# A change to a kernel

A Trainium2 kernel in raw Bass. Each change is traced through the code before it is run; then its result is given, and at the end why.

## The inputs

The reference program's inputs, by name, type and shape:

~~~text
L0_attn_hidden_states: float32 [4, 512, 512]
L0_attn_wq: float32 [512, 512]
L0_attn_bq: float32 [512]
L0_attn_wk: float32 [512, 512]
L0_attn_bk: float32 [512]
L0_attn_wv: float32 [512, 512]
L0_attn_bv: float32 [512]
L0_attn_wl: float32 [512, 512]
L0_attn_bl: float32 [512]
L0_ffn_w1: float32 [1376, 512]
L0_ffn_w2: float32 [1376, 512]
L0_ffn_w3: float32 [512, 1376]
~~~

## The kernel

This version passes the check below. Parts that the changes do not touch are left out, as marked.

~~~python
from contextlib import ExitStack
import numpy as np
import concourse.bass as bass
from concourse import mybir
F32 = mybir.dt.float32
F32R = mybir.dt.float32r
BF16 = mybir.dt.bfloat16
ALU = mybir.AluOpType
ACT = mybir.ActivationFunctionType
AX = mybir.AxisListType
P = 128
NF4 = np.array([-1.0, -0.6961928009986877, -0.5250730514526367, -0.39491748809814453,
# ... lines 13 to 16 left out
BOUNDS = (NF4[:-1] + NF4[1:]) * np.float32(0.5)
LEVELS = len(BOUNDS)
QBLOCK = 64
EPS = 1e-5
TINY = 1.2e-38
STEEP = float(2.0 ** 64)
# ... lines 23 to 25 left out
def layer_kernel(nc, x, wq, bq, wk, bk, wv, bv, w1, w2, w3, out):
    B, S, E = x.shape
    T = B * S
    KC = E // P
    H, D = 32, 16
    HID = w1.shape[0]
    NJ = -(-HID // P)
    HLAST = HID - (NJ - 1) * P
    Q4 = 4
    BK, TB = 512, 256
    NBK, NHB = T // BK, T // TB
    TI, GI = TB // Q4, 16
    NG = TI // GI
    GG = NHB * NG
    DV = D + 1
    MV = Q4 * DV
# ... lines 42 to 44 left out
    TS = TB + 16
    GROUPS = [range(0, 4), range(4, 8), range(8, NJ)]
    NJG = 4
    STEPS = [(g, b, j) for g in range(len(GROUPS)) for b in range(NBK) for j in GROUPS[g]]
    NS = len(STEPS)
    BLOCK_OF = [g * NBK + b for g, b, _ in STEPS]
    LAST_STEP = [max(s for s in range(NS) if BLOCK_OF[s] == n) for n in range(3 * NBK)]
    FIRST_STEP = [min(s for s in range(NS) if BLOCK_OF[s] == n) for n in range(3 * NBK)]
    def rows_of(j):
        return HLAST if j == NJ - 1 else P
    UNITS = []
    for g, js in enumerate(GROUPS):
        UNITS += [("w", g, j) for j in js] + [("t", g, t) for t in range(2)]
    NU = len(UNITS)
    NU0 = len(GROUPS[0]) + 2
    def valid(g):
        return min(HID, P * (GROUPS[g][-1] + 1)) - P * GROUPS[g][0]
    def even_width(g):
        return -(-valid(g) // QBLOCK) * QBLOCK
    def odd_width(g):
        return -(-(valid(g) + QBLOCK // 2) // QBLOCK) * QBLOCK
    def width(u):
        kind, g, _ = UNITS[u]
        return 2 * E if kind == "w" else even_width(g) + odd_width(g)
    def parts_of(u):
        kind, _, j = UNITS[u]
        return rows_of(j) if kind == "w" else P
# ... lines 72 to 90 stand in the diff
            TURNS += [("w", 1, c) for c in range(KC)] + [("w", 2, c) for c in range(KC)]
# ... lines 92 to 125 stand in the diff
    HIGH = {key: n for n, key in enumerate(k for k in TURNS if k[0] != "ct")}
    with ExitStack() as both, ExitStack() as proj, ExitStack() as att:
        def sb(name, shape, dt, stack=both):
            return stack.enter_context(nc.sbuf_tensor(name, shape, dt))
        def sem(name):
            return both.enter_context(nc.semaphore(name))
        def bank(name, n):
            return both.enter_context(nc.psum_tensor(name, [P, n, 512], F32))
        ident = sb("ident", [P, P], F32)
        bias = sb("bias", [P, 3, KC], F32)
# ... lines 136 to 142 left out
        crec = sb("crec", [P, 2, 7 * Q4], F32)
        smax = sb("smax", [P, 2, GI], F32)
        nf_max = sb("nf_max", [P, 2, NBMAX], F32)
        nf_den = sb("nf_den", [P, NBMAX], F32)
# ... lines 147 to 163 stand in the diff
        stacks = (st_0, st_1)
        ctx = sb("ctx", [MV, H, P], F32, att)
        prob = sb("prob", [P, 2, GI, H], F32, att)
# ... lines 167 to 181 stand in the diff
        ps_p = bank("ps_p", 4)
        s_ident = sem("s_ident")
        s_const = sem("s_const")
        s_vzero = sem("s_vzero")
        s_pad = sem("s_pad")
        s_x = [sem(f"s_xin{b}") for b in range(NBK)]
        s_w = [sem(f"s_win{i}") for i in range(3)]
        s_bias = sem("s_bias")
        s_tr = sem("s_tr")
        s_th = sem("s_th")
        s_tl = sem("s_tl")
        s_proj = sem("s_proj")
        s_qh = sem("s_qh")
        s_qr = sem("s_qr")
# ... lines 196 to 206 stand in the diff
        s_exp = sem("s_exp")
        s_probT = sem("s_probT")
        s_pv = sem("s_pv")
        s_ctx = sem("s_ctx")
        s_crec = sem("s_crec")
        s_y = sem("s_y")
# ... lines 213 to 222 left out
        s_nrec = sem("s_nrec")
        s_nnorm = sem("s_nnorm")
# ... lines 225 to 230 stand in the diff
        s_silu = sem("s_silu")
        s_hid = sem("s_hid")
# ... lines 233 to 235 left out
        s_sum = sem("s_sum")
# ... lines 237 to 244 left out
        def wait(eng, s, value):
            if value > 0:
                eng.wait_ge(s, value)
# ... lines 248 to 258 stand in the diff
        def slot_of(i, part):
            return part if i == 0 else 2 - part
        def psum_free(eng, tau):
            b, k = divmod(tau, 3 * KC)
            if k < 2 * KC:
                eng.wait_ge(s_qr, 2 * KC * b + k + 1)
            else:
                eng.wait_ge(s_vev, KC * b + k - 2 * KC + 1)
        def down_over(eng, step):
            n = BLOCK_OF[step]
            if step == LAST_STEP[n]:
                eng.wait_ge(s_sum, Q4 * (n + 1))
            else:
# ... lines 272 to 283 stand in the diff
            kind, u, s = key
            kind, g, k = UNITS[u]
            src = turn_bank(("f", u, s))
            if kind == "w":
                jj, rows = k - GROUPS[g][0], rows_of(k)
                src = src.rearrange("p (c h) -> p c h", c=KC)[:, :, 0:rows]
                return src, [t[:, s, :, jj * P:jj * P + rows] for t in f1[g % 2]]
            js = GROUPS[g][2 * s:2 * s + 2]
            rows, n = rows_of(js[-1]), len(js)
            src = src.rearrange("h (j r p) -> h j r p", j=2, r=2)[0:rows, 0:n]
            dst = [t[0:rows, 2 * s:2 * s + n, TB * k:TB * k + TB].rearrange("h j (p r) -> h j r p", r=2)
                   for t in f3[g % 2]]
            if n == 1:
                src, dst = src[:, 0], [d[:, 0] for d in dst]
            return src, dst
        def cols(b, e=None):
            return slice(Q4 * b, Q4 * b + Q4)
        block = both.enter_context(nc.Block())
        @block.sync
        def _(sp):
            loaded = [0]
            def load_x(b):
                for e in range(2):
# ... lines 307 to 318 stand in the diff
                    return
                loaded[0] += 1
                kind, g, k = UNITS[u]
                wait(sp, s_ny, LEVELS * (u - 1))
                if kind == "w":
                    for w in range(2):
                        sp.dma_start(nf_w[0:parts_of(u), u % 2, E * w:E * w + E],
                                     (w1, w2)[w][P * k:P * k + parts_of(u), :]).then_inc(s_nld[u % 2], 16)
                else:
                    rows = w3_pairs[P * k:P * k + P]
                    first, n, odd = P * GROUPS[g][0], even_width(g), odd_width(g)
                    sp.dma_start(nf_w[:, u % 2, 0:n], rows[:, first:first + n]).then_inc(s_nld[u % 2], 16)
                    first += HID - QBLOCK // 2
                    sp.dma_start(nf_w[:, u % 2, n:n + odd], rows[:, first:first + odd]).then_inc(s_nld[u % 2], 16)
            def levels(n, state=[0]):
# ... lines 334 to 339 stand in the diff
                for first, n in runs:
                    sp.dma_start(stack[row:row + D * n].rearrange("r h t -> r (h t)"),
                                 qk_d[i, hb, first * E:(first + n) * E].rearrange("(r h) t -> r (h t)", h=H)
                                 ).then_inc(s_ld, 16)
# ... lines 344 to 362 stand in the diff
            for tau in range(3 * KC * NBK + 1):
                b, k = divmod(tau - 1, 3 * KC)
                if tau and k < 2 * KC:
                    i, m = divmod(k, KC)
                    n = 2 * KC * b + k
# ... lines 368 to 386 stand in the diff
            sp.wait_ge(s_vzero, 1 + Q4)
            load_v(0)
            load_stack(0, 1)
# ... lines 390 to 405 stand in the diff
                    sp.dma_start(x1_d[b, :, :, c], x1_st[:, c % 2].bitcast(F32)).then_inc(s_stx[c % 2], 16)
            def load_x1(n):
                if n == 0:
                    sp.wait_ge(s_score, GG)
                elif n == 1:
                    sp.wait_ge(s_tr, TURN[("ct", NBK - 1, len(HEADS) - 1)] + 1)
                else:
                    sp.wait_ge(s_up, LAST_STEP[n - 2] + 1)
                x1_stored(sp, n % NBK)
                sp.dma_start(x1_hl[n % 2][:].bitcast(F32), x1_d[n % NBK]).then_inc(s_ldx[n % 2], 16)
            def store_out(b, q):
                sp.wait_ge(s_o, Q4 * b + q + 1)
                for e in range(2):
                    t0 = BK * b + TB * e + TI * q
                    sp.dma_start(of[t0:t0 + TI, :], part[TI * e:TI * e + TI, Q4 * b + q]).then_inc(s_out, 16)
            load_x1(0)
# ... lines 422 to 428 stand in the diff
                        sp.wait_ge(s_tl, TURN[key] + 1)
                        sp.dma_start(x1_d[bb, :, :, c], x1_st[:, c % 2].bitcast(F32)).then_inc(s_stx[c % 2], 16)
# ... lines 431 to 438 left out
            sp.wait_ge(s_out, 16 * 2 * Q4 * NBK)
        @block.gpsimd
        def _(pool):
            pool.memset(qk_p[:, :, :, BK:], 0.0).then_inc(s_pad, 1)
            pool.memset(ident[:], 0.0).then_inc(s_ident, 1)
            pool.wait_ge(s_ident, 1)
            pool.affine_select(out=ident[:], in_=ident[:], compare_op=ALU.not_equal, fill=1.0, base=0,
                               pattern=[[-1, P]], channel_multiplier=1).then_inc(s_ident, 1)
            for i in range(LEVELS):
# ... lines 448 to 457 stand in the diff
                pool.tensor_tensor(rstd[:], ve[:], half_neg[:], ALU.pow).then_inc(s_rstd, 1)
            for n in range(Q4 * NBK):
                q = n % Q4
                pool.wait_ge(s_ve2, n + 1)
                wait(pool, s_o, n - Q4 + 1)
                pool.tensor_tensor(rstd[:, q:q + 1], ve[:, q:q + 1], half_neg[:, 0:1], ALU.pow).then_inc(s_rstd2, 1)
        @block.scalar
        def _(act):
            level = [0]
            def steep(n):
                for at in range(level[0], min(level[0] + n, LEVELS * NU)):
# ... lines 469 to 473 left out
                    act.activation(nf_y[0:p, at % NY, 0:w], nf_w[0:p, u % 2, 0:w], ACT.Identity,
                                   bias=bound_b[0:p, i:i + 1], scale=STEEP).then_inc(s_ny, 1)
                level[0] = min(level[0] + n, LEVELS * NU)
            def high(key):
                act.wait_ge(s_tr, TURN[key] + 1)
                kind, k, c = key
                if kind == "w":
                    dst, src = w_hl[k][:, 0, c], turn_bank(key)
                elif kind == "x":
                    if k >= 2:
                        act.wait_ge(s_proj, 3 * KC * (k - 1))
                    dst, src = x_hl[k % 2][:, 0, c], turn_bank(key)
                elif kind == "xt":
                    wait(act, s_stx[c % 2], 16 * (2 * k + c // 2))
                    dst, src = x1_st[:, c % 2, 0], turn_bank(key)
                else:
                    src, dst = turn_shape(key)
                    dst = dst[0]
                    g = UNITS[k][1]
                    if g == 0:
                        act.wait_ge(s_score, GG)
                    elif g == 1:
                        x1_stored(act, NBK - 1)
                    else:
                        down_over(act, NBK * NJG - 1)
                act.activation(dst, src, ACT.Copy).then_inc(s_th, 1)
            def part_high(n):
                b, k = divmod(n, 2 * KC)
# ... lines 502 to 520 stand in the diff
                act.activation(prob[:, G % 2], prob[:, G % 2], ACT.Exp, scale=1.0 / float(np.sqrt(np.float32(D)))
                               ).then_inc(s_exp, 1)
            def context(G):
                hb, g = divmod(G, NG)
                b, e = divmod(hb, 2)
                act.wait_ge(s_pv, G + 1)
                if e == 0 and g == 0 and b:
# ... lines 528 to 534 stand in the diff
                for q in range(Q4):
                    t = part[:, Q4 * b + q]
                    act.activation(t, t, ACT.Identity, bias=nmr[:, q:q + 1], scale=rstd[:, q:q + 1]
                                   ).then_inc(s_x1, 1)
            def norm_2(b, q):
# ... lines 540 to 550 stand in the diff
                i, m = divmod(k, KC)
                if b == 0 and i < 2:
                    high(("w", i + 1, m))
# ... lines 554 to 560 left out
                else:
                    if m == 0:
                        part_middle(2 * KC * b + 2 * KC - 1)
# ... lines 564 to 584 stand in the diff
                g, b, j = STEPS[s]
                rows = rows_of(j)
                act.wait_ge(s_gate, s + 1)
                if s == 0:
                    act.wait_ge(s_y, len(HEADS) * NBK)
                wait(act, s_hl, s - 1)
                act.activation(silu[0:rows, s % 2], ps_s[0:rows, 0], ACT.Silu).then_inc(s_silu, 1)
# ... lines 592 to 605 left out
        def _(pe):
# ... lines 607 to 610 left out
            def turn(key):
                n = TURN[key]
                wait(pe, s_tl, n - 1)
                kind, k, c = key
                dst = turn_bank(key)
                if kind == "w":
                    pe.wait_ge(s_w[k], 16 * Q4)
                    for m in range(KC):
                        t = pe.transpose(dst[:, m * P:(m + 1) * P], wst[:, k % 2, m, c * P:(c + 1) * P], ident[:])
                elif kind == "x":
                    pe.wait_ge(s_x[k], 32)
                    for q in range(Q4):
                        t = pe.transpose(dst.rearrange("p (e q i) -> p e q i", e=2, q=Q4)[:, :, q],
                                         part[:, Q4 * k + q, c * P:(c + 1) * P], ident[:])
                elif kind == "ct":
                    pe.wait_ge(s_ctx, 2 * NG * (k + 1))
                    for a, h in enumerate(HEADS[c]):
                        t = pe.transpose(dst[:, a * MV:(a + 1) * MV], ctx[:, h], ident[0:MV, 0:MV])
                elif kind == "xt":
                    pe.wait_ge(s_x1, Q4 * (k + 1))
                    for q in range(Q4):
# ... lines 632 to 651 stand in the diff
                i, m = divmod(k, KC)
                if tau >= 3:
                    psum_free(pe, tau - 3)
                if k == 0:
                    pe.wait_ge(s_th, HIGH[("x", b, KC - 1)] + 1)
                    pe.wait_ge(s_tl, TURN[("x", b, KC - 1)] + 1)
                if b == 0 and m == 0:
                    pe.wait_ge(s_th, HIGH[("w", i, KC - 1)] + 1)
                    pe.wait_ge(s_tl, TURN[("w", i, KC - 1)] + 1)
# ... lines 661 to 665 left out
            def scores(G):
                hb, g = divmod(G, NG)
                if g == 0:
                    pe.wait_ge(s_ldq[hb % 2], 16 * 3 * (hb // 2 + 1))
                    pe.wait_ge(s_ldk[hb % 2], 16 * 3 * (hb // 2 + 1))
                wait(pe, s_ssub, G - 1)
                q_st, k_st = stacks[hb % 2]
                for i in range(GI):
                    for q in range(Q4):
                        s = q * TI + g * GI + i
                        t = pe.matmul(ps_s[32 * q:32 * q + 32, G % 2, i * H:(i + 1) * H],
                                      q_st[:, :, s], k_st[:, :, s], start=True, stop=True)
# ... lines 678 to 691 stand in the diff
                g, b, j = STEPS[s]
                n, jj, rows = BLOCK_OF[s], j - GROUPS[g][0], rows_of(j)
                if s == FIRST_STEP[n]:
                    pe.wait_ge(s_ldx[n % 2], 16 * (n // 2 + 1))
                if b == 0:
                    last = ("f", UNITS.index(("w", g, j)), 1)
                    pe.wait_ge(s_th, HIGH[last] + 1)
                    pe.wait_ge(s_tl, TURN[last] + 1)
# ... lines 700 to 709 left out
            def down(s):
                g, b, j = STEPS[s]
                n, jj, rows = BLOCK_OF[s], j - GROUPS[g][0], rows_of(j)
# ... lines 713 to 735 left out
            for tau in range(3 * KC * NBK):
                b, k = divmod(tau, 3 * KC)
                i, m = divmod(k, KC)
                if b == 0 and i < 2:
                    turn(("w", i + 1, m))
                elif b + 1 < NBK and i == 2:
                    turn(("x", b + 1, m))
# ... lines 743 to 751 stand in the diff
                    turn(key)
            values(GG - 2)
            for key in TAIL_1:
# ... lines 755 to 770 left out
        def _(dve):
# ... lines 772 to 782 left out
            def reciprocal(u):
                p, nb = parts_of(u), width(u) // QBLOCK
                dve.wait_ge(s_nden, u + 1)
                dve.reciprocal(nf_rec[0:p, 0:nb], nf_den[0:p, 0:nb]).then_inc(s_nrec, 1)
            def normalise(u):
                p, w = parts_of(u), width(u)
                dve.wait_ge(s_nrec, u + 1)
                v = blocks(nf_w[0:p, u % 2, 0:w])
                dve.tensor_tensor(v, v, nf_rec[0:p, 0:w // QBLOCK].unsqueeze(2).to_broadcast(
                    [p, w // QBLOCK, QBLOCK]), ALU.mult).then_inc(s_nnorm, 1)
# ... lines 793 to 799 stand in the diff
            def lift(n):
# ... lines 801 to 811 stand in the diff
                        dve.wait_ge(s_nacc, at)
                        dve.scalar_tensor_tensor(out=acc, in0=y, scalar=float(NF4[i + 1]), in1=acc,
# ... lines 814 to 819 left out
            def low(key):
                dve.wait_ge(s_th, HIGH[key] + 1)
                kind, k, c = key
                src = turn_bank(key)
# ... lines 824 to 831 left out
                dve.tensor_tensor(lo, src, hi.bitcast(F32), ALU.subtract).then_inc(s_tl, 1)
            def part_rest(n):
                b, k = divmod(n, 2 * KC)
# ... lines 835 to 846 stand in the diff
            def highest(G):
                dve.wait_ge(s_score, G + 1)
# ... lines 849 to 853 left out
            def swap(G):
                dve.wait_ge(s_exp, G + 1)
# ... lines 856 to 876 stand in the diff
                    dve.bn_stats(st6[:, q], part[:, Q4 * b + q]).then_inc(s_bn, 1)
                for q in range(Q4):
                    dve.wait_ge(s_bn, Q4 * b + q + 1)
                    dve.bn_aggr(mv[:, q], st6[:, q]).then_inc(s_mv, 1)
                dve.wait_ge(s_mv, Q4 * (b + 1))
                dve.tensor_scalar(ve[:], mv[:, :, 1], EPS, None, ALU.add).then_inc(s_ve, 1)
            def mean_shift(b):
                dve.wait_ge(s_rstd, b + 1)
                dve.scalar_tensor_tensor(out=nmr[:], in0=mv[:, :, 0], scalar=-1.0, in1=rstd[:],
                                         op0=ALU.mult, op1=ALU.mult).then_inc(s_nmr, 1)
# ... lines 887 to 908 left out
            for G in range(GG):
                highest(G)
                if G:
                    swap(G - 1)
                else:
# ... lines 914 to 932 stand in the diff
            mean_shift(NBK - 1)
            for key in TAIL_3[2:]:
                low(key)
            def drain(n):
                b = n % NBK
                for q in range(Q4):
                    dve.wait_ge(s_sum, Q4 * n + q + 1)
                    t = part[:, Q4 * b + q]
                    dve.tensor_tensor(t, ps_p[:, q], t, ALU.add).then_inc(s_drain, 1)
# ... lines 942 to 956 left out
            for s in range(NS):
                g, b, j = STEPS[s]
                n, rows = BLOCK_OF[s], rows_of(j)
# ... lines 960 to 975 left out
def kernel(**inputs):
# ... lines 977 to 980 left out
    for name in _INS:
        a = np.ascontiguousarray(inputs[name])
        arrays[f"in_{name}"] = a
        args.append(nc.dram_tensor(f"in_{name}", a.shape, mybir.dt.from_np(a.dtype), kind="ExternalInput").ap())
    shape = inputs["L0_attn_hidden_states"].shape
    args.append(nc.dram_tensor("out_0", shape, F32, kind="ExternalOutput").ap())
# ... lines 987 to 989 left out
~~~

## The check

Each version is built for the chip and then run in the instruction-level simulator with its race detector on. The run must end, and the outputs must be finite and agree with the reference within bounds. A version can fail by a data race, a semaphore race, a deadlock, NaN or inf, wrong values, a read of memory that it has not written, or a refusal by the build. The simulator fills memory that was never written with NaN and refuses most reads of bytes that still belong to an earlier tile. The race detector takes semaphore waits and drains, with what follows from them, as order. Queue order serves between TensorE's matmuls and transposes, except in the row-tile case below; on another engine it does not order a compute instruction's write after an earlier compute instruction's read, whatever the distance. It also counts as data races, when nothing orders them, two engines on one PSUM bank and 32-partition quadrant, reads included; two matmuls from different row tiles of one tiling mode into one bank and quadrant; and two Pool instructions in which different Q7 cores both read or both write the same 16 partitions, the cores being counted from each operand's start partition. A wait on an engine's compute instruction covers its earlier compute instructions. Most reads of SBUF or PSUM bytes last written under another tensor's name are refused, padding included.

## Change 1, to the kernel above

~~~diff
--- before.py
+++ after.py
@@ -72,19 +72,21 @@
     WMAX = max(width(u) for u in range(NU))
     NBMAX = WMAX // QBLOCK
     NY = 3
+    NQK, NV, NPV = 6, 4, 4
+    TV = TI + 8
     xf = x.rearrange("b s e -> (b s) e")
     of = out.rearrange("b s e -> (b s) e")
     w3_pairs = w3.rearrange("(r two) h -> r (two h)", two=2)
     qk_d = nc.dram_tensor("qk_parts", [2, NHB, 3 * E, TS], BF16, kind="Internal").ap()
     v_d = nc.dram_tensor("v_blocks", [NHB, E, TB], F32, kind="Internal").ap()
+    dq_d = nc.dram_tensor("dequantised", [NU, P, WMAX], F32, kind="Internal").ap()
     x1_d = nc.dram_tensor("x1_parts", [NBK, P, 2, KC, BK], F32, kind="Internal").ap()
-    LV_P = [1, 1, 1, 1, 1, 1, 1, 1, 1, 2, 1, 2] * NBK
-    LV_P[:4] = [0] * 4
+    LV_P = [1, 1, 1, 1, 1, 1, 1, 1, 1, 2, 2, 2] * NBK
+    LV_P[:4] = [0, 1, 1, 1]
     LV_A = [2] * GG
-    LV_F = [(2, 2)] * (8 * NJG) + [(0, 0)] * (NS - 8 * NJG)
-    LV_F[:2] = [(0, 2)] * 2
-    LV_F[2] = (0, 4)
-    LV_F[4:20] = [(2, 3)] * 16
+    for b in range(NBK - 1):
+        LV_A[8 * b + 10:8 * b + 13] = [1, 1, 1]
+    LV_F = [(2, 3)] * (8 * NJG) + [(0, 0)] * (NS - 8 * NJG)
     TURNS = [("w", 0, c) for c in range(KC)] + [("x", 0, c) for c in range(KC)]
     for b in range(NBK):
         if b == 0:
@@ -92,34 +94,43 @@
         if b + 1 < NBK:
             TURNS += [("x", b + 1, c) for c in range(KC)]
     HEADS = [range(0, 7), range(7, 14), range(14, 21), range(21, 28), range(28, 32)]
-    CT_AT = {8 * b + 10: b for b in range(NBK - 1)}
-    XT_AT = {8 * b + 13 + k: [("xt", b, 2 * k), ("xt", b, 2 * k + 1)] for b in range(NBK - 1) for k in range(2)}
+    CT_AT, XT_AT, MOMENTS_AT, NORM_AT, F_AT = {}, {}, {}, {}, {}
+    for b in range(NBK - 1):
+        for k in range(len(HEADS)):
+            CT_AT.setdefault(8 * b + 10 + k // 2, []).append(("ct", b, k))
+        MOMENTS_AT[8 * b + 12] = b
+        NORM_AT[8 * b + 13] = b
+        for c in range(KC):
+            XT_AT.setdefault(8 * b + 14 + c // 2, []).append(("xt", b, c))
+    LATE = {8 * b + 8 + k: 8 * b + 13 for b in range(NBK - 1) for k in range(2)}
+    CONTEXT_AT = {}
     for G in range(GG):
-        if G in CT_AT:
-            TURNS += [("ct", CT_AT[G], k) for k in range(len(HEADS))]
-        TURNS += XT_AT.get(G, [])
-    TAIL_1 = [("f", 0, s) for s in range(2)]
-    TAIL_2 = [("f", u, s) for u in range(1, 3) for s in range(2)]
-    TAIL_3 = [("f", u, s) for u in range(3, NU0) for s in range(2)]
+        CONTEXT_AT.setdefault(max(G + 3, LATE.get(G, 0)), []).append(G)
+    for G in range(GG):
+        TURNS += CT_AT.get(G, []) + XT_AT.get(G, [])
+    T_UNITS = [u for u in range(NU0) if UNITS[u][0] == "t"]
+    W_UNITS = [u for u in range(NU0) if UNITS[u][0] == "w"]
+    TAIL_1 = [("f", u, s) for u in T_UNITS for s in range(2)]
+    TAIL_2 = [("f", u, s) for u in W_UNITS[:1] for s in range(2)]
+    TAIL_3 = [("f", u, s) for u in W_UNITS[1:] for s in range(2)]
     TURNS += TAIL_1 + TAIL_2 + [("ct", NBK - 1, k) for k in range(len(HEADS))] + TAIL_3
     F_TURNS = {0: [("xt", NBK - 1, 0), ("xt", NBK - 1, 1)], 1: [("xt", NBK - 1, 2), ("xt", NBK - 1, 3)]}
     done = 0
-    finished = {}
+    finished = []
     for at, n in enumerate(LV_P + LV_A + [sum(p) for p in LV_F]):
         done += n
         while len(finished) < NU and done >= LEVELS * (len(finished) + 1):
-            finished[len(finished)] = at - len(LV_P) - len(LV_A)
-    for u in range(len(finished), NU):
-        finished[u] = 8 * NJG
+            finished.append(at - len(LV_P) - len(LV_A))
+    assert len(finished) == NU and finished[NU0 - 1] < -4
+    RELOAD_AT = {}
     at = 2
     for u in range(NU0, NU):
         g = UNITS[u][1]
-        at = max(at, finished[u] + 1, (g - 2) * NBK * NJG + NBK * NJG + 1 if g == 2 else 0)
-        for s in range(2):
-            if len(F_TURNS.get(at, [])) >= 2:
-                at += 1
-            F_TURNS.setdefault(at, []).append(("f", u, s))
-    assert done >= LEVELS * NU
+        at = max(at, finished[u] + 2, NBK * NJG + 2 if g == 2 else 0)
+        if len(F_TURNS.get(at, [])) >= 2:
+            at += 1
+        F_TURNS[at] = [("f", u, s) for s in range(2)]
+        RELOAD_AT.setdefault(max(finished[u] + 1, 0 if g == 1 else NBK * NJG + 1), []).append(u)
     for s in range(NS):
         TURNS += F_TURNS.get(s, [])
     TURN = {key: n for n, key in enumerate(TURNS)}
@@ -147,17 +158,16 @@
         nf_rec = sb("nf_rec", [P, NBMAX], F32)
         part = sb("part", [P, T // P, E], F32)
         nf_w = sb("nf_w", [P, 2, WMAX], F32)
-        nf_acc = sb("nf_acc", [P, 2, WMAX], F32)
+        nf_acc = sb("nf_acc", [P, WMAX], F32)
+        nf_st = sb("nf_st", [P, WMAX], F32)
         nf_y = sb("nf_y", [P, NY, WMAX], F32)
         w_hl = [sb(f"w_hl{i}", [P, 2, KC, E], F32R, proj) for i in range(3)]
         x_hl = [sb(f"x_hl{i}", [P, 2, KC, BK], F32R, proj) for i in range(2)]
-        qk_p = sb("qk_p", [P, 3, 3, BK + TS - TB], BF16, proj)
+        qk_p = sb("qk_p", [P, NQK, 3, BK + TS - TB], BF16, proj)
         qk_r = sb("qk_r", [P, 3, BK], F32, proj)
-        v_t = sb("v_t", [P, 2, BK], F32, proj)
-        gap = sb("gap", [P, 256], F32, proj)
+        v_t = sb("v_t", [P, NV, BK], F32, proj)
+        room = sb("room", [P, 2200], F32, proj)
         wst = sb("wst", [P, 2, KC, E], F32, proj)
-        gap2 = sb("gap2", [P, 640], F32, proj)
-        dq0 = sb("dq0", [P, 2 * E * len(GROUPS[0]) + 2 * (even_width(0) + odd_width(0))], F32, proj)
         proj.close()
         st_0 = [sb(n, [KS, H, TS], BF16, att) for n in ("q_st0", "k_st0")]
         st_1 = [sb(n, [KS, H, TS], BF16, att) for n in ("q_st1", "k_st1")]
@@ -167,15 +177,22 @@
         probT = sb("probT", [P, 2, GI, H], F32, att)
         y_tmp = sb("y_tmp", [P, 7 * Q4 * D], F32, att)
         x1_st = sb("x1_st", [P, 2, 2, BK], F32R, att)
-        v_bd = sb("v_bd", [P, MV, TI], F32, att)
+        v_bd_1 = sb("v_bd_1", [P, MV, TV], F32, att)
+        v_bd_0 = sb("v_bd_0", [P, MV, TV], F32, att)
+        v_bd = (v_bd_0, v_bd_1)
         att.close()
-        f1_a = [sb(n, [P, 2, KC, NJG * P], F32R) for n in ("f1_ha", "f1_la")]
-        f3_a = [sb(n, [P, NJG, E], F32R) for n in ("f3_ha", "f3_la")]
+        f1_la = sb("f1_la", [P, 2, KC, NJG * P], F32R)
+        f3_la = sb("f3_la", [P, NJG, E], F32R)
+        f3_ha = sb("f3_ha", [P, NJG, E], F32R)
+        f1_ha = sb("f1_ha", [P, 2, KC, NJG * P], F32R)
         x1_hl = [sb(f"x1_hl{i}", [P, 2, KC, BK], F32R) for i in range(2)]
         hid_hl = sb("hid_hl", [P, 2, 2, BK], F32R)
         silu = sb("silu", [P, 2, BK], F32)
-        f1_b = [sb(n, [P, 2, KC, NJG * P], F32R) for n in ("f1_hb", "f1_lb")]
-        f3_b = [sb(n, [P, NJG, E], F32R) for n in ("f3_hb", "f3_lb")]
+        f1_hb = sb("f1_hb", [P, 2, KC, NJG * P], F32R)
+        f1_lb = sb("f1_lb", [P, 2, KC, NJG * P], F32R)
+        f3_lb = sb("f3_lb", [P, NJG, E], F32R)
+        f3_hb = sb("f3_hb", [P, NJG, E], F32R)
+        f1_a, f3_a, f1_b, f3_b = (f1_ha, f1_la), (f3_ha, f3_la), (f1_hb, f1_lb), (f3_hb, f3_lb)
         f1, f3 = (f1_a, f1_b), (f3_a, f3_b)
         ps_t = bank("ps_t", 2)
         ps_s = bank("ps_s", 2)
@@ -196,11 +213,11 @@
         s_qm = sem("s_qm")
         s_ql = sem("s_ql")
         s_vev = sem("s_vev")
-        s_stq = [sem(f"s_stq{i}") for i in range(3)]
-        s_stv = [sem(f"s_stv{i}") for i in range(2)]
+        s_stq = [sem(f"s_stq{i}") for i in range(NQK)]
+        s_stv = [sem(f"s_stv{i}") for i in range(NV)]
         s_ldq = [sem(f"s_ldq{i}") for i in range(2)]
         s_ldk = [sem(f"s_ldk{i}") for i in range(2)]
-        s_ldv = sem("s_ldv")
+        s_ldv = [sem(f"s_ldv{i}") for i in range(2)]
         s_score = sem("s_score")
         s_smax = sem("s_smax")
         s_ssub = sem("s_ssub")
@@ -225,6 +242,8 @@
         s_ny = sem("s_ny")
         s_nacc = sem("s_nacc")
         s_dq = sem("s_dq")
+        s_dst = sem("s_dst")
+        s_rld = [sem(f"s_rld{u}") for u in range(NU)]
         s_ldx = [sem(f"s_ldx{i}") for i in range(2)]
         s_gate = sem("s_gate")
         s_up = sem("s_up")
@@ -248,11 +267,11 @@
         def of_slot(n, slot, slots):
             return (n - slot + slots - 1) // slots
         def parts_stored(eng, tiles):
-            for r in range(3):
-                wait(eng, s_stq[r], 32 * of_slot(tiles, r, 3))
+            for r in range(NQK):
+                wait(eng, s_stq[r], 32 * of_slot(tiles, r, NQK))
         def values_stored(eng, tiles):
-            for r in range(2):
-                wait(eng, s_stv[r], 16 * of_slot(tiles, r, 2))
+            for r in range(NV):
+                wait(eng, s_stv[r], 16 * of_slot(tiles, r, NV))
         def x1_stored(eng, b):
             for r in range(2):
                 eng.wait_ge(s_stx[r], 16 * 2 * (b + 1))
@@ -272,12 +291,6 @@
                 eng.wait_ge(s_down, step + 1 - n)
         def blocks(t):
             return t.rearrange("p (b k) -> p b k", k=QBLOCK)
-        def dequantised(u):
-            kind, g, k = UNITS[u]
-            if u >= NU0:
-                return nf_acc[0:parts_of(u), u % 2, 0:width(u)]
-            at = 2 * E * k if kind == "w" else 2 * E * len(GROUPS[0]) + width(u) * k
-            return dq0[:, at:at + width(u)]
         def turn_bank(key):
             return ps_t[:, TURN[key] % 2]
         def turn_shape(key):
@@ -307,12 +320,6 @@
                     sp.dma_start(part[TI * e:TI * e + TI, cols(b)],
                                  xf[BK * b + TB * e:BK * b + TB * e + TB, :].rearrange("(q i) f -> i q f", q=Q4)
                                  ).then_inc(s_x[b], 16)
-            def load_w(i):
-                if i == 2:
-                    sp.wait_ge(s_tr, TURN[("w", 0, KC - 1)] + 1)
-                w = (wq, wk, wv)[i].rearrange("(h m q) e -> q h m e", m=KC, q=Q4)
-                for q in range(Q4):
-                    sp.dma_start(wst[32 * q:32 * q + 32, i % 2], w[q]).then_inc(s_w[i], 16)
             def load_unit():
                 u = loaded[0]
                 if u == NU:
@@ -334,6 +341,32 @@
                 state[0] += n
                 while loaded[0] < NU and state[0] >= LEVELS * (loaded[0] - 1):
                     load_unit()
+            def store_unit(u):
+                sp.wait_ge(s_dq, u + 1)
+                sp.dma_start(dq_d[u, 0:parts_of(u), 0:width(u)], nf_st[0:parts_of(u), 0:width(u)]).then_inc(s_dst, 16)
+            stored = [0]
+            def store_units(slot):
+                while stored[0] < NU and finished[stored[0]] < slot:
+                    store_unit(stored[0])
+                    stored[0] += 1
+            def reload(u):
+                kind, g, k = UNITS[u]
+                sp.wait_ge(s_dst, 16 * (u + 1))
+                if kind == "w":
+                    at = P * (k - GROUPS[g][0])
+                    for w in range(2):
+                        sp.dma_start(f1[g % 2][1][0:parts_of(u), w, :, at:at + P].bitcast(F32),
+                                     dq_d[u, 0:parts_of(u), E * w:E * w + E].rearrange("p (c k) -> p c k", c=KC)
+                                     ).then_inc(s_rld[u], 16)
+                else:
+                    for r, first in enumerate((0, even_width(g) + QBLOCK // 2)):
+                        home = f3[g % 2][1][:, :, TB * k + P * r:TB * k + P * r + P].bitcast(F32)
+                        whole = valid(g) // P
+                        sp.dma_start(home[:, 0:whole], dq_d[u, :, first:first + P * whole].rearrange(
+                            "p (j h) -> p j h", h=P)).then_inc(s_rld[u], 16)
+                        if valid(g) % P:
+                            sp.dma_start(home[:, whole, 0:valid(g) % P],
+                                         dq_d[u, :, first + P * whole:first + valid(g)]).then_inc(s_rld[u], 16)
             def load_stack(i, hb):
                 stack, runs, s_ld = stacks[hb % 2][i], (Q_RUNS, K_RUNS)[i], (s_ldq, s_ldk)[i][hb % 2]
                 row = 0
@@ -344,19 +377,16 @@
                     row += D * n
             def load_v(hb):
                 for q in range(Q4):
-                    sp.dma_start(v_bd[32 * q:32 * q + 32, DV * q:DV * q + D],
+                    sp.dma_start(v_bd[hb % 2][32 * q:32 * q + 32, DV * q:DV * q + D, 0:TI],
                                  v_d[hb].rearrange("(d t) s -> t d s", d=D)[:, :, TI * q:TI * q + TI]
-                                 ).then_inc(s_ldv, 16)
+                                 ).then_inc(s_ldv[hb % 2], 16)
             load_x(0)
-            load_w(0)
             load_unit()
-            load_w(1)
             for i, v in enumerate((bq, bk, bv)):
                 for q in range(Q4):
                     sp.dma_start(bias[32 * q:32 * q + 32, i, :], v.rearrange("(h m q) -> q h m", m=KC, q=Q4)[q],
                                  allow_slow_non_contiguous=True).then_inc(s_bias, 16)
             load_unit()
-            load_w(2)
             for b in range(1, NBK):
                 load_x(b)
             sp.wait_ge(s_pad, 1)
@@ -368,19 +398,19 @@
                     sp.wait_ge(s_ql, n + 1)
                     for e in range(2):
                         sp.dma_start(qk_d[i, 2 * b + e].rearrange("(a f) t -> f a t", a=3)[P * m:P * m + P],
-                                     qk_p[:, n % 3, :, TB * e:TB * e + TS]).then_inc(s_stq[n % 3], 16)
+                                     qk_p[:, n % NQK, :, TB * e:TB * e + TS]).then_inc(s_stq[n % NQK], 16)
                 elif tau:
                     m = k - 2 * KC
                     n = KC * b + m
                     sp.wait_ge(s_vev, n + 1)
                     sp.dma_start(v_d[2 * b:2 * b + 2, P * m:P * m + P].rearrange("e f t -> f e t"),
-                                 v_t[:, n % 2].rearrange("p (e t) -> p e t", e=2)).then_inc(s_stv[n % 2], 16)
+                                 v_t[:, n % NV].rearrange("p (e t) -> p e t", e=2)).then_inc(s_stv[n % NV], 16)
+                store_units(tau - len(LV_P) - len(LV_A))
                 if tau < len(LV_P):
                     levels(LV_P[tau])
-                if tau == 3 * KC * NBK - 4:
-                    sp.wait_ge(s_proj, tau)
-                    parts_stored(sp, 2 * KC)
-                    load_stack(0, 0)
+            sp.wait_ge(s_proj, 3 * KC * NBK - KC)
+            parts_stored(sp, 2 * KC)
+            load_stack(0, 0)
             sp.wait_ge(s_proj, 3 * KC * NBK)
             load_stack(1, 0)
             values_stored(sp, KC)
@@ -390,16 +420,24 @@
             load_stack(1, 1)
             for G in range(GG):
                 hb, g = divmod(G, NG)
+                store_units(G - len(LV_A))
                 levels(LV_A[G])
-                if g == 1 and hb:
-                    sp.wait_ge(s_pv, NG * hb)
-                    values_stored(sp, KC * (hb // 2 + 1))
-                    load_v(hb)
+                if g == 1 and hb + 1 < NHB:
+                    if hb:
+                        sp.wait_ge(s_pv, NG * hb)
+                    else:
+                        sp.wait_ge(s_vzero, 2 + 2 * Q4)
+                    values_stored(sp, KC * ((hb + 1) // 2 + 1))
+                    load_v(hb + 1)
                 if g == 3 and hb + 2 < NHB:
                     sp.wait_ge(s_score, NG * hb + NG)
                     parts_stored(sp, 2 * KC * ((hb + 2) // 2 + 1))
                     load_stack(0, hb + 2)
                     load_stack(1, hb + 2)
+                if G == GG - NG:
+                    sp.wait_ge(s_score, GG - NG)
+                    for u in T_UNITS + W_UNITS:
+                        reload(u)
                 for key in XT_AT.get(G, []):
                     _, b, c = key
                     sp.wait_ge(s_tl, TURN[key] + 1)
@@ -422,7 +460,14 @@
             load_x1(1)
             for s in range(NS):
                 g, b, j = STEPS[s]
+                store_units(s)
                 levels(sum(LV_F[s]))
+                if s == 0:
+                    sp.wait_ge(s_pv, GG)
+                if s == NBK * NJG + 1:
+                    sp.wait_ge(s_sum, Q4 * NBK)
+                for u in RELOAD_AT.get(s, []):
+                    reload(u)
                 for key in F_TURNS.get(s, []):
                     if key[0] == "xt":
                         _, bb, c = key
@@ -448,10 +493,16 @@
                 pool.memset(bound_b[:, i:i + 1], -level_bound(i) * STEEP).then_inc(s_const, 1)
             pool.memset(half_neg[:], -0.5).then_inc(s_const, 1)
             pool.wait_ge(s_tr, TURN[("w", 2, KC - 1)] + 1)
-            pool.memset(v_bd[:], 0.0).then_inc(s_vzero, 1)
-            pool.wait_ge(s_vzero, 1)
-            for q in range(Q4):
-                pool.memset(v_bd[32 * q:32 * q + 32, DV * q + D], 1.0).then_inc(s_vzero, 1)
+            for slot in range(2):
+                if slot:
+                    pool.wait_ge(s_vzero, 1 + Q4)
+                    pool.wait_ge(s_ql, 2 * KC * NBK)
+                    parts_stored(pool, 2 * KC * NBK)
+                    values_stored(pool, KC * NBK)
+                pool.memset(v_bd[slot][:], 0.0).then_inc(s_vzero, 1)
+                pool.wait_ge(s_vzero, (1 + Q4) * slot + 1)
+                for q in range(Q4):
+                    pool.memset(v_bd[slot][32 * q:32 * q + 32, DV * q + D], 1.0).then_inc(s_vzero, 1)
             for b in range(NBK):
                 pool.wait_ge(s_ve, b + 1)
                 pool.wait_ge(s_const, LEVELS + 1)
@@ -502,19 +553,19 @@
                 i, m = divmod(k, KC)
                 tau = 3 * KC * b + k
                 act.wait_ge(s_proj, tau + 1)
-                wait(act, s_stq[n % 3], 32 * (n // 3))
-                act.activation(qk_p[:, n % 3, slot_of(i, 0), 0:BK], ps_p[:, tau % 3], ACT.Identity,
+                wait(act, s_stq[n % NQK], 32 * (n // NQK))
+                act.activation(qk_p[:, n % NQK, slot_of(i, 0), 0:BK], ps_p[:, tau % 3], ACT.Identity,
                                bias=bias[:, i, m:m + 1]).then_inc(s_qh, 1)
             def part_middle(n):
                 i = n % (2 * KC) // KC
                 act.wait_ge(s_qr, n + 1)
-                act.activation(qk_p[:, n % 3, slot_of(i, 1), 0:BK], qk_r[:, n % 3], ACT.Copy).then_inc(s_qm, 1)
+                act.activation(qk_p[:, n % NQK, slot_of(i, 1), 0:BK], qk_r[:, n % 3], ACT.Copy).then_inc(s_qm, 1)
             def value(n):
                 b, m = divmod(n, KC)
                 tau = 3 * KC * b + 2 * KC + m
                 act.wait_ge(s_proj, tau + 1)
-                wait(act, s_stv[n % 2], 16 * (n // 2))
-                act.activation(v_t[:, n % 2], ps_p[:, tau % 3], ACT.Identity, bias=bias[:, 2, m:m + 1]
+                wait(act, s_stv[n % NV], 16 * (n // NV))
+                act.activation(v_t[:, n % NV], ps_p[:, tau % 3], ACT.Identity, bias=bias[:, 2, m:m + 1]
                                ).then_inc(s_vev, 1)
             def exp(G):
                 act.wait_ge(s_ssub, G + 1)
@@ -528,7 +579,7 @@
                     act.wait_ge(s_tr, TURN[("ct", b - 1, len(HEADS) - 1)] + 1)
                 at = TI * e + GI * g
                 act.activation(ctx[:, :, at:at + GI],
-                               ps_p[0:MV, (3, 0)[G % 2]].rearrange("p (i h) -> p h i", h=H), ACT.Copy
+                               ps_p[0:MV, (G + 3) % NPV].rearrange("p (i h) -> p h i", h=H), ACT.Copy
                                ).then_inc(s_ctx, 1)
             def norm_1(b):
                 act.wait_ge(s_nmr, b + 1)
@@ -540,11 +591,18 @@
                 act.wait_ge(s_nmr2, Q4 * b + q + 1)
                 t = part[:, Q4 * b + q]
                 act.activation(t, t, ACT.Identity, bias=nmr[:, q:q + 1], scale=rstd[:, q:q + 1]).then_inc(s_o, 1)
-            act.wait_ge(s_const, LEVELS + 1)
+            def load_w(i):
+                w = (wq, wk, wv)[i].rearrange("(h m q) e -> q h m e", m=KC, q=Q4)
+                for q in range(Q4):
+                    act.dma_start(wst[32 * q:32 * q + 32, i % 2], w[q]).then_inc(s_w[i], 16)
+            load_w(0)
+            load_w(1)
             for c in range(KC):
                 high(("w", 0, c))
+            load_w(2)
             for c in range(KC):
                 high(("x", 0, c))
+            act.wait_ge(s_const, LEVELS + 1)
             act.wait_ge(s_bias, 16 * 3 * Q4)
             for tau in range(3 * KC * NBK):
                 b, k = divmod(tau, 3 * KC)
@@ -564,21 +622,23 @@
                     value(KC * b + m)
                 steep(LV_P[tau])
             for G in range(GG):
-                if G >= 3:
-                    context(G - 3)
+                for at in CONTEXT_AT.get(G, []):
+                    context(at)
                 steep(LV_A[G] // 2)
                 exp(G)
                 for key in XT_AT.get(G, []):
                     high(key)
-                if G - 1 in CT_AT:
-                    norm_1(CT_AT[G - 1])
+                if G in NORM_AT:
+                    norm_1(NORM_AT[G])
                 steep(LV_A[G] - LV_A[G] // 2)
             context(GG - 3)
-            high(TAIL_1[0])
+            for key in TAIL_1:
+                high(key)
             context(GG - 2)
-            high(TAIL_1[1])
+            for key in TAIL_2:
+                high(key)
             context(GG - 1)
-            for key in TAIL_2 + TAIL_3:
+            for key in TAIL_3:
                 high(key)
             norm_1(NBK - 1)
             for s in range(NS):
@@ -632,20 +692,19 @@
                         t = pe.transpose(dst[:, q * P:(q + 1) * P], part[:, Q4 * k + q, c * P:(c + 1) * P], ident[:])
                 else:
                     u, s = k, c
-                    pe.wait_ge(s_dq, u + 1)
-                    src = dequantised(u)
                     kind, g, k = UNITS[u]
+                    pe.wait_ge(s_rld[u], 64 if kind == "t" and valid(g) % P else 32)
                     if kind == "w":
-                        rows = rows_of(k)
+                        rows, jj = rows_of(k), k - GROUPS[g][0]
+                        src = f1[g % 2][1][0:rows, s, :, jj * P:jj * P + P].bitcast(F32)
                         for c in range(KC):
-                            t = pe.transpose(dst[:, c * P:c * P + rows],
-                                             src[:, E * s + P * c:E * s + P * c + P], ident[0:rows, 0:rows])
+                            t = pe.transpose(dst[:, c * P:c * P + rows], src[:, c], ident[0:rows, 0:rows])
                     else:
                         for a, j in enumerate(GROUPS[g][2 * s:2 * s + 2]):
-                            for r, first in enumerate((0, even_width(g) + QBLOCK // 2)):
-                                first += P * (2 * s + a)
+                            src = f3[g % 2][1][:, 2 * s + a, TB * k:TB * k + TB].bitcast(F32)
+                            for r in range(2):
                                 t = pe.transpose(dst[0:rows_of(j), TB * a + P * r:TB * a + P * r + P],
-                                                 src[:, first:first + rows_of(j)], ident[:])
+                                                 src[:, P * r:P * r + rows_of(j)], ident[:])
                 t.then_inc(s_tr, 1)
             def project(tau):
                 b, k = divmod(tau, 3 * KC)
@@ -678,14 +737,14 @@
                 t.then_inc(s_score, 1)
             def values(G):
                 hb, g = divmod(G, NG)
-                if G == 1:
+                if G == 0:
                     pe.wait_ge(s_vev, KC * NBK)
                 if g == 0:
-                    pe.wait_ge(s_ldv, 16 * Q4 * (hb + 1))
+                    pe.wait_ge(s_ldv[hb % 2], 16 * Q4 * (hb // 2 + 1))
                 pe.wait_ge(s_probT, G + 1)
-                wait(pe, s_ctx, G - 1)
+                wait(pe, s_ctx, G - NPV + 1)
                 for i in range(GI):
-                    t = pe.matmul(ps_p[0:MV, (3, 0)[G % 2], i * H:(i + 1) * H], v_bd[:, :, g * GI + i],
+                    t = pe.matmul(ps_p[0:MV, (G + 3) % NPV, i * H:(i + 1) * H], v_bd[hb % 2][:, :, g * GI + i],
                                   probT[:, G % 2, i], start=True, stop=True)
                 t.then_inc(s_pv, 1)
             def gate_up(s):
@@ -743,9 +802,8 @@
                 project(tau)
             for G in range(GG):
                 scores(G)
-                if G in CT_AT:
-                    for k in range(len(HEADS)):
-                        turn(("ct", CT_AT[G], k))
+                for key in CT_AT.get(G, []):
+                    turn(key)
                 if G >= 2:
                     values(G - 2)
                 for key in XT_AT.get(G, []):
@@ -793,7 +851,8 @@
             def scale(u):
                 p, w = parts_of(u), width(u)
                 dve.wait_ge(s_nacc, LEVELS * (u + 1))
-                dve.tensor_tensor(blocks(dequantised(u)), blocks(nf_acc[0:p, u % 2, 0:w]),
+                wait(dve, s_dst, 16 * u)
+                dve.tensor_tensor(blocks(nf_st[0:p, 0:w]), blocks(nf_acc[0:p, 0:w]),
                                   nf_max[0:p, u % 2, 0:w // QBLOCK].unsqueeze(2).to_broadcast(
                                       [p, w // QBLOCK, QBLOCK]), ALU.mult).then_inc(s_dq, 1)
             BEFORE = {9: biggest, 10: denominator, 11: reciprocal, 12: normalise}
@@ -801,11 +860,10 @@
                 for at in range(level[0], min(level[0] + n, LEVELS * NU)):
                     u, i = divmod(at, LEVELS)
                     p, w = parts_of(u), width(u)
-                    acc, y = nf_acc[0:p, u % 2, 0:w], nf_y[0:p, at % NY, 0:w]
+                    acc, y = nf_acc[0:p, 0:w], nf_y[0:p, at % NY, 0:w]
                     dve.wait_ge(s_ny, at + 1)
                     if i == 0:
-                        if u - 2 >= NU0:
-                            dve.wait_ge(s_tr, TURN[("f", u - 2, 1)] + 1)
+                        wait(dve, s_dq, u)
                         dve.tensor_scalar(acc, y, float(NF4[1]), float(NF4[0]), ALU.min, ALU.max
                                           ).then_inc(s_nacc, 1)
                     else:
@@ -835,12 +893,12 @@
                 i, m = divmod(k, KC)
                 dve.wait_ge(s_qh, n + 1)
                 dve.scalar_tensor_tensor(out=qk_r[:, n % 3], in0=ps_p[:, (3 * KC * b + k) % 3],
-                                         scalar=bias[:, i, m:m + 1], in1=qk_p[:, n % 3, slot_of(i, 0), 0:BK],
+                                         scalar=bias[:, i, m:m + 1], in1=qk_p[:, n % NQK, slot_of(i, 0), 0:BK],
                                          op0=ALU.add, op1=ALU.subtract).then_inc(s_qr, 1)
             def part_low(n):
                 i = n % (2 * KC) // KC
                 dve.wait_ge(s_qm, n + 1)
-                dve.tensor_tensor(qk_p[:, n % 3, slot_of(i, 2), 0:BK], qk_r[:, n % 3], qk_p[:, n % 3, slot_of(i, 1), 0:BK],
+                dve.tensor_tensor(qk_p[:, n % NQK, slot_of(i, 2), 0:BK], qk_r[:, n % 3], qk_p[:, n % NQK, slot_of(i, 1), 0:BK],
                                   ALU.subtract).then_inc(s_ql, 1)
             def scores_of(G):
                 return ps_s[:, G % 2].rearrange("p (i t) -> p i t", t=H)
@@ -856,21 +914,21 @@
                 wait(dve, s_pv, G - 1)
                 dve.transpose(probT[:, G % 2].rearrange("p i h -> p (i h)"),
                               prob[:, G % 2].rearrange("p i h -> p (i h)")).then_inc(s_probT, 1)
-            def add_context(b):
-                for k, hs in enumerate(HEADS):
-                    key = ("ct", b, k)
-                    n, h = len(HEADS) * b + k, len(hs)
-                    dve.wait_ge(s_tr, TURN[key] + 1)
-                    src = turn_bank(key)[:, 0:h * MV].rearrange("p (h q d) -> p h q d", q=Q4, d=DV)
-                    rec = crec[:, k % 2, 0:h * Q4].rearrange("p (h q) -> p h q", q=Q4)
-                    dve.reciprocal(rec, src[:, :, :, D]).then_inc(s_crec, 1)
-                    dve.wait_ge(s_crec, n + 1)
-                    tmp = y_tmp[:, 0:h * Q4 * D].rearrange("p (h q d) -> p h q d", q=Q4, d=D)
-                    dve.tensor_tensor(tmp, src[:, :, :, 0:D], rec.unsqueeze(3).to_broadcast([P, h, Q4, D]), ALU.mult
-                                      ).then_inc(s_tl, 1)
-                    dve.wait_ge(s_tl, TURN[key] + 1)
-                    y = part[:, cols(b), D * hs[0]:D * (hs[-1] + 1)].rearrange("p q (h d) -> p h q d", d=D)
-                    dve.tensor_tensor(y, y, tmp, ALU.add).then_inc(s_y, 1)
+            def add_context(key):
+                _, b, k = key
+                hs = HEADS[k]
+                n, h = len(HEADS) * b + k, len(hs)
+                dve.wait_ge(s_tr, TURN[key] + 1)
+                src = turn_bank(key)[:, 0:h * MV].rearrange("p (h q d) -> p h q d", q=Q4, d=DV)
+                rec = crec[:, k % 2, 0:h * Q4].rearrange("p (h q) -> p h q", q=Q4)
+                dve.reciprocal(rec, src[:, :, :, D]).then_inc(s_crec, 1)
+                dve.wait_ge(s_crec, n + 1)
+                tmp = y_tmp[:, 0:h * Q4 * D].rearrange("p (h q d) -> p h q d", q=Q4, d=D)
+                dve.tensor_tensor(tmp, src[:, :, :, 0:D], rec.unsqueeze(3).to_broadcast([P, h, Q4, D]), ALU.mult
+                                  ).then_inc(s_tl, 1)
+                dve.wait_ge(s_tl, TURN[key] + 1)
+                y = part[:, cols(b), D * hs[0]:D * (hs[-1] + 1)].rearrange("p q (h d) -> p h q d", d=D)
+                dve.tensor_tensor(y, y, tmp, ALU.add).then_inc(s_y, 1)
             def moments(b):
                 dve.wait_ge(s_y, len(HEADS) * (b + 1))
                 for q in range(Q4):
@@ -914,19 +972,21 @@
                     parts_stored(dve, 2 * KC * NBK)
                     values_stored(dve, KC * NBK)
                 shift(G)
-                if G - 1 in CT_AT:
-                    mean_shift(CT_AT[G - 1])
+                if G in NORM_AT:
+                    mean_shift(NORM_AT[G])
                 lift(LV_A[G] // 2)
-                if G in CT_AT:
-                    add_context(CT_AT[G])
-                    moments(CT_AT[G])
+                for key in CT_AT.get(G, []):
+                    add_context(key)
+                if G in MOMENTS_AT:
+                    moments(MOMENTS_AT[G])
                 for key in XT_AT.get(G, []):
                     low(key)
                 lift(LV_A[G] - LV_A[G] // 2)
             swap(GG - 1)
             for key in TAIL_1 + TAIL_2:
                 low(key)
-            add_context(NBK - 1)
+            for k in range(len(HEADS)):
+                add_context(("ct", NBK - 1, k))
             moments(NBK - 1)
             for key in TAIL_3[:2]:
                 low(key)
~~~

### Trace

1. Hunks in order.
- Constants NQK=6, NV=4, NPV=4, TV=72; DRAM `dq_d`; new LV_P, LV_A, LV_F.
- CT_AT split over three G; MOMENTS_AT, NORM_AT, LATE, CONTEXT_AT, RELOAD_AT; tails reordered.
- `nf_acc` single, `nf_st` new; `qk_p`, `v_t` deeper; `room` replaces `gap`, `gap2`, `dq0`.
- `v_bd` doubled; f1/f3 reordered.
- Semaphores per slot, `s_ldv[2]`, `s_dst`, `s_rld[u]`.
- `dequantised` removed; `load_w` moved from SP to ACT.
- `store_unit`, `reload` on SP; `load_v` per slot.
- SP loops: `store_units`, later `load_stack(0, 0)`, `load_v(hb + 1)`, reloads.
- Pool zeroes two `v_bd` slots.
- ACT, PE, DVE: new slot indices, bank `(G + 3) % NPV`, "f" turns read `f1/f3[..][1]`, `scale` writes `nf_st`, `add_context` per key.

2. Sizes. E = H·D = 512, KC=4, TI=64, NG=4, MV=68, NJ=11 or 12. `8 * NJG` and `NBK*NJG` suggest NBK=4, GG=32. Sum of LV_P: 15·4 = 60, and the first four fall from 4 to 3: 59. LV_A: 64 − 9 = 55. Total 114 before the FFN; six units need 90. They finish at 90−59 = 31 levels into LV_A: G0..9 give 20, G10..12 give 23, G13..16 give 31. So finished[5] = 16−32 = −16 < −4. LV_F adds 160, total 274 ≥ 15·17 or 15·18 = 270. The assert holds.

3. SBUF aliasing in bytes per partition, from the base of `proj`. `w_hl` 3×16384 = 49152; `x_hl` to 81920; `qk_p` 6·3·528·2 = 19008, to 100928; `qk_r` 6144, to 107072; `v_t` 8192, to 115264; `room` 8800, to 124064; `wst` 16384, to 140448.
`att`: four stacks of 32·272·2 = 17408, to 69632; `ctx` 16384, to 86016; `prob` to 90112; `probT` to 94208; `y_tmp` 1792, to 96000; `x1_st` 8192, to 104192; `v_bd_1` 68·72·4 = 19584, to 123776; `v_bd_0` to 143360.
`v_bd_0` covers the tail of `room` and all of `wst`: the Pool wait on the last "w" turn orders the memset after the PE reads. `v_bd_1` covers `qk_r`, `v_t`, `room`: waits `s_ql`, `values_stored` at full counts close it.
FFN: `f1_la` 0–16384, `f3_la` –24576, `f3_ha` –32768, `f1_ha` –49152, `x1_hl` –81920, `hid_hl` –90112, `silu` –94208, `f1_hb` –110592, `f1_lb` –126976, `f3_lb` –135168, `f3_hb` –143360. The old total was the same 143360; `nf_acc`+`nf_st` equal the old `nf_acc`. No growth.

4. Group 0 reload at G=28. It writes `f1_la`, `f3_la`, bytes 0–24576, inside `st_0` (0–34816). The last reader of `st_0` is hb=6, scores 24..27; `sp.wait_ge(s_score, GG - NG)` = 28 covers them. `st_1` serves hb=7 and is untouched.
Group 1 reload writes `f1_lb`, `f3_lb` over both `v_bd`; `sp.wait_ge(s_pv, GG)` at s=0 precedes it. Group 2 reload at s ≥ 17 waits `s_sum` 16, after group 0's down pass.

5. In-place turn: PE reads the low buffer, `low` on DVE overwrites it. For "w", turn s reads `[0:rows, s, :, jj*P:+P]` and `low` writes `[:, s, :, jj*P:+rows]`, after `s_th`, which follows `s_tr`. For "t", turn s reads j = 2s, 2s+1, columns TB·k.., and `low` writes exactly those. No other turn's source is hit. Layout: r=0 at `P*r`, first 0; r=1 first `even_width + 32`, as the removed code. `s_rld` is 64 when the ragged DMAs exist, else 32: counts match. The ragged read `P*r:P*r+rows_of(j)` equals the written `0:valid % P`.

6. Unit chain. `scale(u)` waits `s_dst` 16u; `store_unit(u)` waits `s_dq` u+1; so store u cannot issue before store u−1 landed: one DMA in flight, no ambiguous count. `lift` at i=0 waits `s_dq` u, ordering the `nf_acc` overwrite after `scale(u−1)`. This needs `scale(u-1)` issued before that lift on DVE; the call site is left out. `store_units(slot)` issues store u at slot finished+1, well before `scale(u+1)` is due. `dq_d` reads stay in written rows and width. Reload at finished+1 comes after `store_units(s)` in the same trip.

7. Deferred contexts. b=0: LATE holds G=8,9 until 13; CONTEXT_AT[13] = [8,9,10]. context(8) waits for turn ("ct",0,4), issued on PE at G=12. PE: values(G−2) waits `s_ctx` ≥ G−5: at G=12, values(10) needs 7; at G=13, values(11) needs 8; at G=14, values(12) needs 9, i.e. context(8). "ct" at G=10 needs `s_ctx` 8: context(7) on ACT at G=10 needs `s_pv` 8, values(7) at PE G=9. No cycle. Turn ("ct",0,2) at G=11 waits `s_tl` from DVE's G=10; DVE G=10 needs score 11. norm_1 at ACT G=13 needs mean_shift at DVE 13, after moments at 12. "xt" at PE 14 needs `s_x1`. At ACT 13, context(10) needs values(10), which needs swap(10), exp(10): earlier. Tail: contexts 29..31 explicit; CONTEXT_AT keys 32..34 unused. Last b=2: LATE 24,25 → 29; fine.

8. PSUM banks. values(G) writes bank (G+3)%4 after context(G−4) read the same bank: `s_ctx` ≥ G−3. G=0 uses bank 3, G=1..3 banks 0..2, held by projection; `s_vev` 16 at G=0 covers ACT's reads. DVE's `part_rest` reads: project(tau) waited `psum_free(tau−3)`, and tau 47 follows frees through 44, all q/k tiles. Closed.

9. Tail on PE versus ACT. The PE tail lines are left out and unchanged: old TAIL_1 had 2 keys, now 4. ACT: context(29), high TAIL_1, context(30), high TAIL_2, context(31). PE: values(30), TAIL_1 turns, then unseen. Turn n waits `s_tl` n−1, DVE lows after swap(31), which needs exp(31) and `s_pv` 30: before. ACT's TAIL_2 highs precede context(31); TURNS puts TAIL_2 before the "ct" turns that need `s_ctx` 32. values(31) needs only `s_ctx` 28. No cycle in printed lines. `high` for g=0 writes `f3_ha`, `f1_ha` (24576–49152, over both stacks) after `s_score` GG.

10. ACT `load_w`. HWDGE from ACT is legal. load_w(2) overwrites `wst` slot 0; `high(("w",0,3))` waited `s_tr` on ACT just before, so the PE reads are done. `s_const` now waited before the first `steep`.

11. `load_v(hb+1)` at g=1 overwrites the slot of hb−1: `s_pv` ≥ 4hb covers values up to 4hb−1. hb=0 waits `s_vzero` 10. Pool's slot-0 memsets end at 5 and slot 1 waits for 5 first, so SP's wait 5 is unambiguous. Next load on the same `s_ldv` is after `s_pv`, hence after PE's wait. `v_bd` padding 64..72 is never read.

12. `load_stack(0,0)` writes bytes 0–17408: `w_hl[0]` and the first 1024 bytes of `w_hl[1]`; `s_proj` 44 covers all q, k projections. `load_stack(·,1)` reaches 69632, into `x_hl`, after `s_proj` 48. `qk_p` slots: part_high waits `s_stq[n%6]` 32·(n//6); `qk_r` stays mod 3 with ordering in unseen lines; part_rest(n) follows part_low(n−3)'s read on DVE, previously ordered through `s_stq[n%3]` ← `s_ql`. That chain is now to n−6. Is it replaced? part_rest(n) waits `s_qh` n+1, from `s_proj` tau+1, from `psum_free(tau−3)` = `s_qr` n−2: part_rest(n−3) only. part_low(n−3) is issued after part_rest(n−3), so that wait does not cover it. part_middle(n−3) waits `s_qr` only. The hunks show part_rest and part_low whole: no `s_ql` or `s_qm` wait in part_rest. DVE completion waits known to PE: `s_tl` on turns, present only in some taus. For b=0, i<2, turn(m) waits `s_tl` n−1, lows two turns back, roughly tau−2; for b≥1, i<2 there are no turns. At b=1, k=3, n=11: write of `qk_r[:,2]` versus part_low(8)'s read. Known DVE progress is part_rest(8); SP's store wait on `s_ql` reaches ACT only for n−6. Queue order does not order a write after an earlier read on DVE. Race.

13. Weighing. Counts, banks, aliasing and reloads close. The `qk_r` write in part_rest(n) lost its order after part_low(n−3) when `s_stq` went from 3 to 6 slots. The forecast is a data race on `qk_r` in the projection phase; the DVE loop is left out.

Verdict before the run: it fails with a data race (chance of passing: 14 in 100).

### Result

The version passed the check. It also gave the right result on a Trainium2 chip.

## Why change 1 passed

A near version failed with a data race:

~~~text
RaceCondition: Serialization hazard (Pool instruction with Q7 core 0 writing SBUF partitions 32-47 then Pool instruction with Q7 core 2 writing SBUF partitions 32-47): the earlier instruction is Pool instruction #27 and engine Pool is only synchronized with Pool instructions through #25 when the current instruction issues; two Q7 cores both reading, or both writing, the same 16 SBUF partitions at the same time can corrupt data and hang the Pool engine (seen on trn2 hardware). Make the Pool engine wait for the earlier instruction's completion before it issues the current one.
Earlier instruction:
[cut]
~~~

From that version to this one:

~~~diff
--- before.py
+++ after.py
@@ -496,4 +496,5 @@
             for slot in range(2):
                 if slot:
+                    pool.wait_ge(s_vzero, 1 + Q4)
                     pool.wait_ge(s_ql, 2 * KC * NBK)
                     parts_stored(pool, 2 * KC * NBK)
~~~

The tightest spot is the new Pool loop over `v_bd`. Slot 0 ends with four `pool.memset(v_bd[slot][32 * q:32 * q + 32, DV * q + D], 1.0)`, and slot 1 opens with the full-width `pool.memset(v_bd[slot][:], 0.0)`.

The deciding rule comes from the message and the check: two Q7 cores, counted from each operand's start partition, must not write the same 16 partitions unordered. Different tensors do not exempt them.

The message names no lines. Likely #25 is slot 0's zero fill and #27 the q=1 memset, where core 0 writes partitions 32-47. In slot 1's zero fill, core 2 writes them. `pool.wait_ge(s_vzero, 1 + Q4)` waits for all five slot-0 memsets and closes this. The other slot-1 waits did not cover #27. The original kernel had no later `v_bd` fill.

The Trainium skill, "GPSIMD Engine Reference", agrees that consecutive Pool instructions are no barrier between cores. Harm on a chip from the near version: not run.

The trace's `qk_r` race was not reported here. Likely `dve.wait_ge(s_nacc, at)` in `lift` closes it.

The trace in hindsight. Step 12 went wrong: "Known DVE progress is part_rest(8)". It followed only the chains through `psum_free`, `s_tl` and `s_stq`, and it assumed DVE never waits on itself.

The printed `lift` has `dve.wait_ge(s_nacc, at)`, or `wait(dve, s_dq, u)` at i=0, and `LV_P` is at least 1 in every trip after the first. A wait on a DVE instruction covers its earlier ones. If `lift` runs once per trip, as `steep(LV_P[tau])` does on ACT, part_low(8) is likely covered before part_rest(11) (not run).

Step 13 noted "the DVE loop is left out" yet ranked the race as found.

Step 11 credited "slot 1 waits for 5 first" only with making SP's count unambiguous. No step tested the Q7 core rule. The counts and byte ranges of steps 2 and 3 recount correctly, except that step 3's "old total" of 143360 holds for the FFN tensors alone: the old `proj` region, with `dq0`, ended at 146720, so "No growth" still stands.

To carry over. When a deeper ring removes a wait that ordered a same-engine overwrite, list every wait in that engine's trip, waits on its own semaphores included, before calling a race. When a full-width Pool write is added after Pool writes that start at another partition, check for a wait on their completion count.
